# A change to a kernel

A Trainium2 kernel in raw Bass. Each change is traced through the code before it is run; then its result is given, and at the end why.

## The inputs

From the reference program:

~~~python
kernel_name = 'mk_flamingo_gated_d1_seqx_r4_2958f5'
~~~

The reference program's inputs, by name, type and shape:

~~~text
x: float32 [16, 256, 256]
ctx_1024: float32 [16, 256, 256]
g_xattn: float32 [1]
g_ffn: float32 [1]
L0_xattn_igate_w: float32 [8, 768]
L0_xattn_igate_b: float32 [8]
L0_xattn_fgate_w: float32 [8, 768]
L0_xattn_fgate_b: float32 [8]
L0_xattn_ln_scale: float32 [256]
L0_ffn_gate_w: float32 [256, 8]
L0_ffn_ew1: float32 [8, 256, 512]
L0_ffn_ew2: float32 [8, 256, 512]
L0_ffn_ew3: float32 [8, 512, 256]
L0_ffn_sw1: float32 [256, 512]
L0_ffn_sw2: float32 [256, 512]
L0_ffn_sw3: float32 [512, 256]
~~~

## The kernel

This version passes the check below. Parts that the changes do not touch are left out, as marked.

~~~python
from contextlib import ExitStack
import concourse.bass as bass
from concourse import mybir
F32 = mybir.dt.float32
F16 = mybir.dt.float16
BF16 = mybir.dt.bfloat16
I32 = mybir.dt.int32
U32 = mybir.dt.uint32
ALU = mybir.AluOpType
ACT = mybir.ActivationFunctionType
AX = mybir.AxisListType
P = 128
LN_EPS = 1e-5
# ... lines 14 to 19 stand in the diff
    if isinstance(value, int) and value <= 0:
        return
    eng.wait_ge(sem, value)
class Steps:
    def __init__(self, eng, sem, base=0):
        self.eng, self.sem, self.base, self.n = eng, sem, base, 0
    def then(self, instruction):
        instruction.then_inc(self.sem, 1)
        self.n += 1
        self.eng.wait_ge(self.sem, self.base + self.n)
def stepped(eng, unroll, total, step):
    for u in range(unroll):
        step(u, u, 0)
    with eng.Fori(1, total // unroll) as i:
        for u in range(unroll):
            step(unroll * i + u, u, i)
def looped(eng, unroll, first, end, step):
    with eng.Fori(0, (end - first) // unroll) as i:
        for u in range(unroll):
            step(unroll * i + (first + u), (first + u) % unroll, i + (first + u) // unroll)
def within(b, lag, batches):
    return not isinstance(b, int) or 0 <= b - lag < batches
def flamingo_block(nc, x, ctx_in, g_xattn, g_ffn, igate_w, igate_b, fgate_w, fgate_b, ln_scale,
                   gate_w, ew1, ew2, ew3, sw1, sw2, sw3, out):
# ... lines 44 to 50 stand in the diff
    TT = B * TPB
    C = D // P
    HPC = NH // C
    BH = B * NH
    DONE = TPB * (B - 3)
    assert BH == P and DH == 32 and HID == 4 * P and TPB == 2
    QK_SCALE = DH ** -0.5
    HSIDE = TPB * (NH // 2) * (DH + 1)
    KH = HID // P
# ... lines 60 to 64 left out
    ROW = 2 * D + 32
    es = ExitStack()
    with es:
        def sb(name, shape, dt, stack=es):
            return stack.enter_context(nc.sbuf_tensor(name, shape, dt))
        def sem(name):
            return es.enter_context(nc.semaphore(name))
# ... lines 72 to 74 left out
        qk = nc.dram_tensor("qk_split", [B, 2, 2, NH, DH, S], F16, kind="Internal").ap()
        slots = nc.dram_tensor("slots", [(NT + PADS) * P, ROW // 2], U32, kind="Internal").ap()
        am = nc.dram_tensor("gate_parts", [3, 2, BH, S], BF16, kind="Internal").ap()
        ident = sb("ident", [P, P], F32)
        ident_h = sb("ident_h", [P, P], F16)
        earlier = sb("earlier", [P, P], BF16)
        ones_b = sb("ones_b", [P, P], BF16)
        pad_row = sb("pad_row", [P, ROW // 2], U32)
        xs = sb("xs", [P, TT, D], F32)
        stage = sb("stage", [P, 2, PIECE], F32)
        half = sb("half", [P, TT], F32)
        small = sb("small", [P, 7, TT], F32)
        mean = sb("mean", [P, TT], F32)
        rstd = sb("rstd", [P, TT], F32)
        stats = sb("stats", [P, TT, 6], F32)
        gains = sb("gains", [P, 2], F32)
        gains_in = sb("gains_in", [P, 2], F32)
        ps = es.enter_context(nc.psum_tensor("ps", [P, 8, 512], F32))
        early = ExitStack()
        with early:
# ... lines 95 to 101 stand in the diff
            gw_tmp = sb("gw_tmp", [P, C, 2 * NH], F32, early)
# ... lines 103 to 108 stand in the diff
            lf = sb("lf", [P, S], F32, early)
            cs = sb("cs", [P, S], F32, early)
            am32 = sb("am32", [P, 2, S], F32, early)
            am_r = sb("am_r", [P, 2, S], F32, early)
            am_p = sb("am_p", [P, 3, 2, S], BF16, early)
# ... lines 114 to 135 stand in the diff
        xr = xr_w[:].bitcast(F16)
        xt = sb("xt", [P, 2, 2 * D], F16)
        slot_i = sb("slot_i", [P, TOP, TT], U32)
        tile_e = sb("tile_e", [P, NT], I32)
        pad_slot = sb("pad_slot", [P, PADS], U32)
        normal_rows = ExitStack()
        with normal_rows:
            xn = sb("xn", [P, 4, D], F32, normal_rows)
        act_g = sb("act_g", [P, HID], F32)
        hid = sb("hid", [P, HID], F32)
        hid_t = sb("hid_t", [P, 2, HID], F16)
        y = sb("y", [P, 2, D], F32)
        row_t = [xt[:, 0], xt[:, 1], hid_t[:, 0], hid_t[:, 1]]
        routing = ExitStack()
        with routing:
            rg = sb("rg", [P, C, E], F32, routing)
            rg16 = sb("rg16", [P, 2, C, E], F16, routing)
# ... lines 153 to 173 left out
        slot_xt = sb("slot_xt", [P, 4, 2 * C, P], F16)
        slot_meta = sb("slot_meta", [P, 4, ROW // 2 - D], U32)
        meta = xr_w[:, :, D:ROW // 2].bitcast(F32)
        gates_ps = ps[:, 4, :].rearrange("p (t g n) -> p t g n", t=TPB, g=2)
        x_in = [sem(f"x_in{u}") for u in range(4)]
        c_in = [sem(f"c_in{u}") for u in range(8)]
        gw_in, vec_in = sem("gw_in"), sem("vec_in")
        consts, pool_step, half_set = sem("consts"), sem("pool_step"), sem("half_set")
        gw_tr, gw_ready = sem("gw_tr"), sem("gw_ready")
        var_ready, rstd_ready = sem("var_ready"), sem("rstd_ready")
        qn_ready, q_tr, k_tr, hi_ready, lo_ready = (sem(n) for n in ("qn_ready", "q_tr", "k_tr", "hi_ready", "lo_ready"))
        split_out = [sem(f"split_out{u}") for u in range(4)]
        gates_done, v_ready = sem("gates_done"), sem("v_ready")
        g_copied, g_tr, exp_ready, ln_ready, nabs_ready = (
            sem(n) for n in ("g_copied", "g_tr", "exp_ready", "ln_ready", "nabs_ready"))
        nd_ready, en_ready, en_tr, en_tok = (sem(n) for n in ("nd_ready", "en_ready", "en_tr", "en_tok"))
        am_ready, am_out = sem("am_ready"), sem("am_out")
# ... lines 191 to 201 stand in the diff
        xn_ready, xhi_ready, xlo_ready, row_tr, row_copied, logits_done = (
            sem(n) for n in ("xn_ready", "xhi_ready", "xlo_ready", "row_tr", "row_copied", "logits_done"))
        lg_read, gap_ready, gap_exp, hot_ready, ranks_done = (
            sem(n) for n in ("lg_read", "gap_ready", "gap_exp", "hot_ready", "ranks_done"))
        routed, meta_set, scattered = sem("routed"), sem("meta_set"), sem("scattered")
        stage_in = [sem(f"stage_in{u}") for u in range(2)]
        slot_xt_in = [sem(f"slot_xt_in{u}") for u in range(4)]
        slot_meta_in = [sem(f"slot_meta_in{u}") for u in range(4)]
        piece_hi, piece_lo = sem("piece_hi"), sem("piece_lo")
        x_tr, xt_ready, up1, up2, silu, hid_ready, hid_tr, hid_hi, hid_lo, down_done = (
            sem(n) for n in ("x_tr", "xt_ready", "up1", "up2", "silu", "hid_ready", "hid_tr", "hid_hi", "hid_lo",
                             "down_done"))
        y_ready, y_out = sem("y_ready"), [sem(f"y_out{u}") for u in range(2)]
        ye_ready, add_turn, added = sem("ye_ready"), sem("add_turn"), sem("added")
        block = es.enter_context(nc.Block())
        @block.sync
        def _(sp):
            def load_x(b, u, i):
                wait_from(sp, x_in[u], 16 * i)
                sp.dma_start(xs[:, at(TPB * b, TPB)], x_v[:, at(TPB * b, TPB)]).then_inc(x_in[u], 16)
            def load_ctx(b, u, i):
                wait_from(sp, k_tr, b - 7)
                wait_from(sp, v_ready, b - 7)
                sp.dma_start(c_raw[:, u], c_v[:, at(TPB * b, TPB)]).then_inc(c_in[u], 16)
            stepped(sp, 4, B, load_x)
            stepped(sp, 8, B, load_ctx)
            for u in range(4):
                sp.wait_ge(split_out[u], 16 * (B // 4))
            def load_qk(b, u):
                for dst, which, parts in ((qs, 0, (0, 1, 0)), (ks, 1, (0, 0, 1))):
                    for r, part in enumerate(parts):
                        sp.dma_start(dst[DH * r:DH * (r + 1), u],
                                     qk[at(b), which, part].rearrange("o h d s -> d (o h) s")).then_inc(heads_in[u], 16)
            def load_gates(b, u):
                sp.dma_start(m_rows[0:3, u], am[:, 0, at(NH * b, NH), :]).then_inc(heads_in[u], 16)
                sp.dma_start(a_rows[3:6, u], am[:, 1, at(NH * b, NH), :]).then_inc(heads_in[u], 16)
            def load_heads(b, u, i):
                sp.wait_ge(s_ready, NH * (b - 1))
# ... lines 240 to 248 left out
            looped(sp, 2, 2, B, load_heads)
            def load_piece(src, slot):
                sp.dma_start(stage[:, slot], src).then_inc(stage_in[slot], 16)
# ... lines 252 to 257 left out
            sp.wait_ge(h_ready, NH // 2 * B)
            sp.wait_ge(residual_added, B)
# ... lines 260 to 281 left out
            slots_h = slots.bitcast(F16)
            def load_rows(k, u, i):
                wait_from(sp, up2, TT + k - 3)
                sp.dma_start_transpose(slot_xt[:, u], slots_h[at(P * k, P), 0:2 * D]).then_inc(slot_xt_in[u], 16)
                wait_from(sp, added, 16 * (k - 3))
                sp.dma_start(slot_meta[:, u], slots[at(P * k, P), D:ROW // 2]).then_inc(slot_meta_in[u], 16)
# ... lines 288 to 291 left out
            looped(sp, 4, 4, NT - 3, load_rows)
# ... lines 293 to 295 left out
        @block.gpsimd
        def _(pool):
# ... lines 298 to 306 left out
            nc.gpsimd.tensor_copy(ident_b[:], ident[:]).then_inc(consts, 1)
            order.then(nc.gpsimd.memset(earlier[:], 1.0))
            order.then(nc.gpsimd.affine_select(out=earlier[:], in_=earlier[:], compare_op=ALU.is_ge, fill=0.0,
                                               base=-1, pattern=[[1, P]], channel_multiplier=-1))
            nc.gpsimd.memset(ones_b[:], 1.0)
            order.then(nc.gpsimd.memset(pad_row[:], 0))
            nc.gpsimd.iota(pad_row[:, D + E:D + E + 1].bitcast(I32), pattern=[[0, 1]], base=TT * P,
                           channel_multiplier=1).then_inc(pad_set, 1)
# ... lines 315 to 356 stand in the diff
            def number(dst, columns, pattern, base):
                order.then(nc.gpsimd.iota(count_i[:, 0:columns], pattern=pattern, base=base, channel_multiplier=0))
                order.then(nc.gpsimd.tensor_copy(dst, count_i[:, 0:columns]))
            number(rev[:], E, [[-1, E]], E)
            number(thresh[:], TT, [[P, TT]], 0)
            number(count_f[:], NT, [[1, NT]], 0)
            order.then(nc.gpsimd.iota(count_i[:, 0:1], pattern=[[0, 1]], base=0, channel_multiplier=1))
# ... lines 364 to 369 left out
            nc.gpsimd.iota(xr_w[:, :, D + E:D + E + 1].bitcast(I32), pattern=[[P, TT], [0, 1]], base=0,
# ... lines 371 to 386 left out
            def add_rows(k, u, i):
# ... lines 388 to 390 left out
                nc.gpsimd.indirect_dma_start(
                    out=out, out_offset=bass.IndirectOffsetOnAxis(
                        ap=slot_meta[:, u, E:E + 1], axis=0),
                    in_=y[:, u % 2], in_offset=None, compute_op=ALU.add).then_inc(added, 16)
            for k in range(4):
                add_rows(k, k, 0)
            looped(pool, 4, 4, NT - 3, add_rows)
            for k in range(NT - 3, NT):
                add_rows(k, k % 4, k // 4)
        @block.scalar
        def _(act):
            act.dma_start(gw_rows[0:NH, :], igate_w).then_inc(gw_in, 16)
            act.dma_start(gw_rows[NH:2 * NH, :], fgate_w).then_inc(gw_in, 16)
            act.dma_start(gains_in[:, 0:1], g_xattn.unsqueeze(0).partition_broadcast(P)).then_inc(vec_in, 16)
            act.dma_start(gains_in[:, 1:2], g_ffn.unsqueeze(0).partition_broadcast(P)).then_inc(vec_in, 16)
            act.dma_start(ln_gain[:], ln_scale.unsqueeze(0).partition_broadcast(P)).then_inc(vec_in, 16)
            act.dma_start(bias[:, 0, :], igate_b.unsqueeze(0).partition_broadcast(P)).then_inc(vec_in, 16)
            act.dma_start(bias[:, 1, :], fgate_b.unsqueeze(0).partition_broadcast(P)).then_inc(vec_in, 16)
# ... lines 409 to 413 left out
                              split[:, u].rearrange("p w l c s -> p (w l) c s")).then_inc(split_out[u], 16)
            def high(b, u, i):
                p = u % 2
                wait_from(act, split_out[u % 4], 16 * (2 * i + u // 4))
                wait_from(act, gates_done, b - 3)
                act.wait_ge(q_tr, b + 1)
                nc.scalar.activation(split[:, u % 4, 0, 0], ps[:, p], ACT.Copy).then_inc(hi_ready, 1)
# ... lines 421 to 428 stand in the diff
            store_split(B - 1, 3)
            act.wait_ge(nabs_ready, 1)
            nc.scalar.activation(zt[:], zt[:], ACT.Exp).then_inc(exp_ready, 1)
            act.wait_ge(exp_ready, 1)
            nc.scalar.activation(zt[:], zt[:], ACT.Ln, bias=1.0).then_inc(ln_ready, 1)
            act.wait_ge(nd_ready, 1)
            nc.scalar.activation(en_h[:], nd[:], ACT.Exp, scale=-1.0).then_inc(en_ready, 1)
            def decays(n, q):
# ... lines 437 to 456 stand in the diff
                                     scale=W_SCALE).then_inc(piece_hi, 1)
            def copy_rows(n, u):
                act.wait_ge(row_tr, n + 1)
                wait_from(act, logits_done, n - 3)
                nc.scalar.activation(row_t[u % 4], ps[:, u % 4, 0:D].bitcast(F16), ACT.Copy).then_inc(row_copied, 1)
            def row_high(n, u, i):
                act.wait_ge(xn_ready, n + 1)
                nc.scalar.activation(xr[:, at(n), 0:D].rearrange("p o d -> p (o d)"), xn[:, u % 4],
                                     ACT.Copy).then_inc(xhi_ready, 1)
# ... lines 466 to 469 left out
            act.wait_ge(residual_added, B)
            for k in range(2):
                piece_high(k, k, 0)
            stepped(act, 8, TT, row_high)
# ... lines 474 to 476 left out
            def copy_x(n, p):
                act.wait_ge(x_tr, n + 1)
                wait_from(act, up2, n - 1)
                nc.scalar.activation(xt[:, p], ps[:, 7, 0:D].bitcast(F16), ACT.Copy).then_inc(xt_ready, 1)
            def gate_silu(n, p):
                act.wait_ge(up1, n + 1)
                wait_from(act, hid_ready, n)
                nc.scalar.activation(act_g[:], ps[:, p], ACT.Silu, scale=1.0 / W_SCALE).then_inc(silu, 1)
            def hid_high(n, p):
                act.wait_ge(hid_tr, n + 1)
                wait_from(act, down_done, n)
                nc.scalar.activation(hid_t[:, 0], ps[:, 4], ACT.Copy).then_inc(hid_hi, 1)
            def expert_y(k, u, i):
# ... lines 490 to 495 left out
                nc.scalar.activation(y[:, u % 2], ps[:, 5, 0:D], ACT.Copy,
                                     scale=slot_meta[:, u, 0:E].bitcast(F32)[:, at(e)]).then_inc(ye_ready, 1)
            def shared_step(n, p, half, with_piece=True):
# ... lines 499 to 502 left out
                if with_piece:
                    piece_high(n + 2, p, half + 1)
# ... lines 505 to 508 left out
            nc.scalar.activation(top[:, 4], top[:, 3], ACT.Exp, scale=1.0 / W_SCALE).then_inc(gap_exp, 1)
# ... lines 510 to 512 left out
            looped(act, 2, 3, PIECES - 2, shared_step)
            looped(act, 2, PIECES - 2, TT - 1, lambda n, p, half: shared_step(n, p, half, False))
# ... lines 515 to 522 left out
            looped(act, 4, 4, NT - 3, expert_step)
# ... lines 524 to 526 left out
        @block.vector
        def _(dve):
            order = Steps(dve, dve_step)
            def layer_stats(tiles):
# ... lines 531 to 538 left out
                nc.vector.tensor_scalar(s[:, 6], s[:, 4], LN_EPS, None, ALU.add).then_inc(var_ready, 1)
            def gate_weights():
# ... lines 541 to 543 left out
                order.then(nc.vector.tensor_scalar(gw_tmp[:], wt[:, 2:4], W_SCALE, None, ALU.mult))
                order.then(nc.vector.scalar_tensor_tensor(gw_sum[:, 1], wt[:, 4:6], W_SCALE, gw_tmp[:], ALU.mult,
                                                          ALU.add))
                order.then(nc.vector.tensor_copy(gw[:, :, 0], gw_sum[:]))
                nc.vector.tensor_tensor(gw[:, :, 1], gw_sum[:], gw[:, :, 0], ALU.subtract).then_inc(gw_ready, 1)
            def x_stats(b, u, i):
                dve.wait_ge(x_in[u], 16 * i + 16)
                for t in range(TPB):
                    last = nc.vector.bn_stats(stats[:, at(TPB * b + t)], xs[:, at(TPB * b + t)])
                last.then_inc(x_stats_done, 1)
            for first, end in ((0, B // 2), (B // 2, B)):
                looped(dve, 4, first, end, x_stats)
# ... lines 556 to 559 left out
            def queries(b, u, i):
                p = u % 2
                wait_from(dve, q_tr, b - 1)
                for t in range(TPB):
                    n = TPB * b + t
                    last = nc.vector.tensor_scalar(qn[:, p, t], xs[:, at(n)].rearrange("p o d -> p (o d)"),
                                                   mean[:, at(n)], rstd[:, at(n)], ALU.subtract, ALU.mult)
                last.then_inc(qn_ready, 1)
            def low(b, u, i):
                p = u % 2
                for w in range(2):
                    dve.wait_ge(hi_ready, 2 * b + w + 1)
                    nc.vector.tensor_tensor(split[:, u, w, 1].rearrange("p c s -> p (c s)"), ps[:, 2 * w + p],
                                            split[:, u, w, 0].rearrange("p c s -> p (c s)"),
                                            ALU.subtract).then_inc(lo_ready, 1)
# ... lines 575 to 581 left out
            looped(dve, 4, 4, B - 4, queries_and_low)
# ... lines 583 to 587 left out
            for g in range(2):
                for t in range(TPB):
                    last = nc.vector.scalar_tensor_tensor(
                        g_tok[:, t, g].rearrange("p (b h) -> p b h", h=NH),
                        gates_ps[:, t, g].rearrange("p (b h) -> p b h", h=NH), 1.0 / W_SCALE,
                        bias[:, g].unsqueeze(1).broadcast_to([P, B, NH]), ALU.mult, ALU.add)
            last.then_inc(g_copied, 1)
            dve.wait_ge(g_tr, 1)
            ig, fg = ps[:, 5, 0:S], ps[:, 5, S:2 * S]
            order.then(nc.vector.tensor_copy(zf[:], fg))
            order.then(nc.vector.scalar_tensor_tensor(zt[:], zf[:], -1.0, zf[:], ALU.mult, ALU.min))
            nc.vector.tensor_scalar(zf[:], zf[:], 0.0, None, ALU.min).then_inc(nabs_ready, 1)
            dve.wait_ge(ln_ready, 1)
            order.then(nc.vector.tensor_tensor(lf[:], zf[:], zt[:], ALU.subtract))
            order.then(nc.vector.tensor_tensor_scan(cs[:], ones[:], lf[:], 0.0, ALU.mult, ALU.add))
            order.then(nc.vector.tensor_tensor(am32[:, 1], ig, cs[:], ALU.subtract))
            order.then(nc.vector.tensor_tensor_scan(lf[:], am32[:, 1], am32[:, 1], -3e38, ALU.max, ALU.max))
            order.then(nc.vector.tensor_scalar(am32[:, 0], lf[:], -1.0, None, ALU.mult))
            order.then(nc.vector.tensor_copy(am_p[:, 0], am32[:]))
            order.then(nc.vector.tensor_tensor(am_r[:], am32[:], am_p[:, 0], ALU.subtract))
            order.then(nc.vector.tensor_copy(am_p[:, 1], am_r[:]))
            order.then(nc.vector.tensor_tensor(am32[:], am_r[:], am_p[:, 1], ALU.subtract))
            nc.vector.tensor_copy(am_p[:, 2], am32[:]).then_inc(am_ready, 1)
            nc.vector.tensor_tensor(nd[:], cs[:], lf[:], ALU.add).then_inc(nd_ready, 1)
            dve.wait_ge(en_tr, 1)
            nc.vector.tensor_scalar(en[:].rearrange("p t n -> p (t n)"), ps[:, 6, 0:S], DEN_EPS, None,
                                    ALU.add).then_inc(en_tok, 1)
            dve.wait_ge(en_tok, 1)
            dve.wait_ge(tanh_ready, 1)
# ... lines 617 to 628 stand in the diff
                h_ps = ps[:, 6 + side, 0:TPB * (NH // 2) * (DH + 1)].rearrange("p (t h e) -> p t h e", t=TPB, h=NH // 2)
                d_ps = ps[:, 6 + side, HSIDE:HSIDE + TPB * (NH // 2)].rearrange("p (t h) -> p t h", t=TPB)
                if part == 0:
                    dve.wait_ge(h_ready, 2 * (m + 1))
                    nc.vector.tensor_copy(den[:, side, 0], h_ps[:, :, :, DH]).then_inc(division, 1)
                elif part == 1:
                    dve.wait_ge(division, 4 * m + 1)
                    nc.vector.scalar_tensor_tensor(d_ps, h_ps[:, :, :, DH], -1.0, den[:, side, 0], ALU.mult,
                                                   ALU.max).then_inc(division, 1)
                elif part == 2:
                    dve.wait_ge(division, 4 * m + 2)
                    nc.vector.scalar_tensor_tensor(
                        den[:, side, 0], d_ps, DEN_EPS, en[:, :, at(NH * b + NH // 2 * side, NH // 2)],
                        ALU.add, ALU.max).then_inc(division, 1)
                else:
# ... lines 644 to 646 left out
                    h_sb = hbuf[:, at(TPB * b, TPB)].rearrange("p t (h d) -> p t h d", h=NH)
                    nc.vector.tensor_tensor(h_sb[:, :, NH // 2 * side:NH // 2 * (side + 1)], h_ps[:, :, :, 0:DH],
                                            den[:, side, 1].unsqueeze(3).broadcast_to([P, TPB, NH // 2, DH]),
                                            ALU.mult).then_inc(h_read, 1)
            def head_stats(b, slot):
                for t in range(TPB):
                    last = nc.vector.bn_stats(h_bn[:, slot, t], hbuf[:, at(TPB * b + t)].rearrange("p o d -> p (o d)"))
                last.then_inc(h_stats, 1)
            def head_mean_var(b, slot):
# ... lines 656 to 676 stand in the diff
            def mix_and_finish(b, u, i):
# ... lines 678 to 689 stand in the diff
                        if k == 1:
# ... lines 691 to 706 stand in the diff
            looped(dve, 2, 4, B, mix_and_finish)
            dve.wait_ge(x1_stats, B - 3)
            layer_stats(slice(0, DONE))
            for b in range(B, B + 3):
                mix_and_finish(b, b % 2, b // 2)
            def piece_low(k, slot):
                dve.wait_ge(piece_hi, k + 1)
                nc.vector.scalar_tensor_tensor(
                    w16[:, at(k), 1].rearrange("p o n -> p (o n)"), stage[:, slot], W_SCALE,
                    w16[:, at(k), 0].rearrange("p o n -> p (o n)"), ALU.mult, ALU.subtract).then_inc(piece_lo, 1)
            dve.wait_ge(x1_stats, B)
            layer_stats(slice(DONE, TT))
            dve.wait_ge(rstd_ready, 3)
            def row_low(n, u):
                dve.wait_ge(xhi_ready, n + 1)
                nc.vector.tensor_tensor(xr[:, at(n), D:2 * D].rearrange("p o d -> p (o d)"), xn[:, u % 4],
                                        xr[:, at(n), 0:D].rearrange("p o d -> p (o d)"), ALU.subtract).then_inc(xlo_ready, 1)
            def normalise(n, u, i):
# ... lines 725 to 727 left out
                nc.vector.tensor_scalar(xn[:, u % 4], xs[:, at(n)].rearrange("p o d -> p (o d)"), mean[:, at(n)],
                                        rstd[:, at(n)], ALU.subtract, ALU.mult).then_inc(xn_ready, 1)
                if not isinstance(n, int) or n > 1:
                    row_low(n - 2, (u - 2) % 4)
                if isinstance(n, int) and n == 3:
                    dve.wait_ge(rg_in, 16 * C)
                    order.then(nc.vector.tensor_scalar(rg16[:, 0], rg[:], W_SCALE, None, ALU.mult))
                    nc.vector.scalar_tensor_tensor(rg16[:, 1], rg[:], W_SCALE, rg16[:, 0], ALU.mult,
                                                   ALU.subtract).then_inc(rg_ready, 1)
                if isinstance(n, int) and n in (5, 7):
                    piece_low((n - 5) // 2, (n - 5) // 2)
            stepped(dve, 8, TT, normalise)
# ... lines 740 to 744 left out
            by_tile = lambda a: a.unsqueeze(2).broadcast_to([P, TT, E])
            by_expert = lambda a: a.unsqueeze(1).broadcast_to([P, TT, E])
            nc.vector.tensor_copy(lg[:].rearrange("p t e -> p (t e)"), ps[:, 6, 0:TT * E]).then_inc(lg_read, 1)
            dve.wait_ge(lg_read, 1)
            def pick(k, values, best):
                order.then(nc.vector.tensor_reduce(top[:, best], values[:], AX.X, ALU.max))
                order.then(nc.vector.tensor_tensor(tmp[:], values[:], by_tile(top[:, best]), ALU.is_equal))
                order.then(nc.vector.tensor_tensor(tmp[:], tmp[:], by_expert(rev[:]), ALU.mult))
# ... lines 753 to 755 left out
            order.then(nc.vector.scalar_tensor_tensor(lg[:], hot[:, 0], -3e38, lg[:], ALU.mult, ALU.add))
            pick(1, lg, 1)
            nc.vector.tensor_tensor(hot_b[:], hot[:, 0], hot[:, 1], ALU.add).then_inc(hot_ready, 1)
            nc.vector.tensor_tensor(top[:, 3], top[:, 1], top[:, 0], ALU.subtract).then_inc(gap_ready, 1)
            def softmax_weights():
                dve.wait_ge(gap_exp, 1)
                order.then(nc.vector.tensor_scalar(top[:, 5], top[:, 4], 1.0, None, ALU.add))
                order.then(nc.vector.reciprocal(top[:, 6], top[:, 5]))
                order.then(nc.vector.tensor_scalar(top[:, 6], top[:, 6], gains[:, 1:2], None, ALU.mult))
                order.then(nc.vector.tensor_tensor(top[:, 7], top[:, 4], top[:, 6], ALU.mult))
            def expert_weights():
                order.then(nc.vector.tensor_tensor(tmp[:], hot[:, 0], by_tile(top[:, 6]), ALU.mult))
                order.then(nc.vector.tensor_tensor(pos[:], hot[:, 1], by_tile(top[:, 7]), ALU.mult))
                dve.wait_ge(meta_set, 1)
                nc.vector.tensor_tensor(meta[:, :, 0:E], tmp[:], pos[:], ALU.add).then_inc(meta_set, 1)
            def routing_ranks():
                dve.wait_ge(ranks_done, 1)
                before = ps[:, 6, 0:TT * E].rearrange("p (t e) -> p t e", e=E)
                totals = ps[:, 6, TT * E:2 * TT * E].rearrange("p (t e) -> p t e", e=E)
                for e in range(E):
                    last = nc.vector.tensor_tensor_scan(cum[:, :, e], ones_t[:], totals[:, :, e], 0.0, ALU.mult, ALU.add)
                order.then(last)
                order.then(nc.vector.tensor_tensor(pos[:], cum[:], totals, ALU.subtract))
# ... lines 779 to 811 left out
            def hid_product(n, p):
# ... lines 813 to 815 left out
                nc.vector.tensor_tensor(hid[:], act_g[:], ps[:, 2 + p], ALU.mult).then_inc(hid_ready, 1)
            def hid_low(n, p):
                dve.wait_ge(hid_hi, n + 1)
                nc.vector.tensor_tensor(hid_t[:, 1], ps[:, 4], hid_t[:, 0], ALU.subtract).then_inc(hid_lo, 1)
            def shared_y(n, p, half):
                dve.wait_ge(down_done, n + 1)
                wait_from(dve, y_out[p], 16 * half)
                nc.vector.scalar_tensor_tensor(y[:, p], ps[:, 5, 0:D], gains[:, 1:2],
                                               xs[:, at(n)].rearrange("p o d -> p (o d)"),
                                               ALU.mult, ALU.add).then_inc(y_ready, 1)
# ... lines 826 to 857 left out
        @block.tensor
        def _(pe):
            pe.wait_ge(consts, 1)
            pe.wait_ge(gw_in, 32)
            for k in range(6):
                last = nc.tensor.transpose(ps[:, 5, 2 * NH * k:2 * NH * (k + 1)], gw_rows[:, P * k:P * (k + 1)],
# ... lines 864 to 866 left out
            def gate_products(b, u):
                pe.wait_ge(lo_ready, 2 * b + 2)
                for t in range(TPB):
                    terms = [(w, l, c, g) for w in range(2) for c in range(C) for l, g in ((0, 0), (0, 1), (1, 0))]
                    for k, (w, l, c, g) in enumerate(terms):
                        last = nc.tensor.matmul(gates_ps[:, t, :, at(NH * b, NH)], split[:, u, w, l, c, P * t:P * (t + 1)],
                                                gw[:, w, g, c, :].rearrange("p (g h) -> p g h", g=2),
                                                start=k == 0, stop=k == len(terms) - 1)
                last.then_inc(gates_done, 1)
            def turn(b, u, i):
                p = u % 2
                wait_from(pe, lo_ready, 2 * b - 2)
                for done, src, bank in ((q_tr, qn[:, p], p), (k_tr, c_raw[:, u], 2 + p)):
                    if bank < 2:
# ... lines 881 to 883 left out
                    for t in range(TPB):
                        for c in range(C):
                            last = nc.tensor.transpose(ps[:, bank, S * c + P * t:S * c + P * (t + 1)],
                                                       src[:, t, P * c:P * (c + 1)], ident[:])
                    last.then_inc(done, 1)
                if not isinstance(b, int) or b > 0:
                    gate_products(b - 1, (u - 1) % 4)
            stepped(pe, 8, B, turn)
            gate_products(B - 1, 3)
            pe.wait_ge(g_copied, 1)
            for g in range(2):
                for t in range(TPB):
                    last = nc.tensor.transpose(ps[:, 5, S * g + P * t:S * g + P * (t + 1)], g_tok[:, t, g, :], ident[:])
            last.then_inc(g_tr, 1)
            pe.wait_ge(en_ready, 1)
            for t in range(TPB):
                last = nc.tensor.transpose(ps[:, 6, P * t:P * (t + 1)], en_h[:, P * t:P * (t + 1)], ident[:])
            last.then_inc(en_tr, 1)
            pe.wait_ge(consts, 2)
            pe.wait_ge(v_ready, B)
# ... lines 904 to 906 left out
            def exponents(b, u, turn, pair):
                n, q = NH // 2 * b + pair, pair % 2
                if pair == 0:
                    pe.wait_ge(heads_in[u], 8 * 16 * (turn + 1))
                wait_from(pe, decay_ready, n - 1)
                for j in range(2):
                    h = 2 * pair + j
                    bank = ps[:, 2 * q + j]
                    nc.tensor.matmul(bank[:, 0:S], a_rows[:, u, h, 0:P], m_rows[:, u, h, :], start=True, stop=False,
                                     skip_group_check=True)
                    nc.tensor.matmul(bank[:, S:S + P], a_rows[:, u, h, P:S], m_rows[:, u, h, P:S], start=False,
                                     stop=False, skip_group_check=True)
                    for k in (0, 2):
                        last = nc.tensor.matmul(bank[:, P * k:P * (k + 1)], ident_b[:], causal[:], start=False,
                                                stop=True, skip_group_check=True)
                last.then_inc(arg_ready, 1)
            def scores(b, u, pair):
                n = NH // 2 * b + pair
                for j in range(2):
                    h = 2 * pair + j
                    wait_from(pe, c_ready, 2 * n - 1 + j)
                    nc.tensor.matmul(ps[:, 4 + j, 0:S], ks[:, u, h, 0:P], qs[:, u, h, :], start=True, stop=True)
                    nc.tensor.matmul(ps[:, 4 + j, S:S + P], ks[:, u, h, P:S], qs[:, u, h, P:S], start=True,
# ... lines 930 to 948 stand in the diff
                    ahead = (b, u, i, pair + 1) if pair < NH // 2 - 1 else None if last else (b + 1, 1 - u, i + u, 0)
                    if ahead:
                        exponents(*ahead)
                    if pair >= 2 or not first:
                        heads(b if pair >= 2 else b - 1, (pair - 2) % (NH // 2))
                    if ahead:
                        scores(ahead[0], ahead[1], ahead[3])
# ... lines 956 to 964 left out
            for pair in (2, 3):
                heads(B - 1, pair)
            SPLIT = ((0, 0), (0, 1), (1, 0))
            def transpose_rows(bank, src):
                view = ps[:, bank, 0:D].bitcast(F16)
# ... lines 970 to 972 left out
            def logits(n, u):
                pe.wait_ge(row_copied, n + 1)
                terms = [(c, a, g) for c in range(C) for a, g in SPLIT]
                for k, (c, a, g) in enumerate(terms):
                    last = nc.tensor.matmul(ps[:, 6, at(E * n, E)], row_t[u][:, D * a + P * c:D * a + P * (c + 1)],
                                            rg16[:, g, c, :], start=k == 0, stop=k == len(terms) - 1)
                last.then_inc(logits_done, 1)
            def row_turn(n, u, i):
                pe.wait_ge(xlo_ready, n + 1)
                wait_from(pe, row_copied, n - 3)
                transpose_rows(u % 4, xr[:, at(n), 0:2 * D].rearrange("p o d -> p (o d)")).then_inc(row_tr, 1)
# ... lines 984 to 987 left out
            stepped(pe, 8, TT, row_turn)
            for n in (TT - 2, TT - 1):
                logits(n, n % 4)
            def ranks():
                pe.wait_ge(hot_ready, 1)
                pe.wait_ge(lg_read, 1)
                nc.tensor.matmul(ps[:, 6, 0:TT * E], earlier[:], hot_b[:].rearrange("p t e -> p (t e)"), start=True,
                                 stop=True)
                nc.tensor.matmul(ps[:, 6, TT * E:2 * TT * E], ones_b[:], hot_b[:].rearrange("p t e -> p (t e)"), start=True,
# ... lines 997 to 1000 left out
            def turn_own(n):
                turn_x(n, xr[:, at(n), 0:2 * D].rearrange("p o d -> p (o d)"))
            def up(n, p, piece, x_t):
                wait_from(pe, hid_ready, n - 1)
                for m, done in ((0, up1), (1, up2)):
                    terms = [(c, a, g) for c in range(C) for a, g in SPLIT]
                    for k, (c, a, g) in enumerate(terms):
                        w = w16[:, at(piece + m), g, HID * c:HID * (c + 1)].rearrange("p o n -> p (o n)")
                        last = nc.tensor.matmul(ps[:, 2 * m + p], x_t[:, D * a + P * c:D * a + P * (c + 1)], w,
                                                start=k == 0, stop=k == len(terms) - 1)
                    last.then_inc(done, 1)
            def down(n, p, piece):
                pe.wait_ge(hid_lo, n + 1)
                terms = [(c, a, g) for c in range(KH) for a, g in SPLIT]
                for k, (c, a, g) in enumerate(terms):
                    w = w16[:, at(piece + 2), g, D * c:D * (c + 1)].rearrange("p o n -> p (o n)")
                    last = nc.tensor.matmul(ps[:, 5, 0:D], hid_t[:, a, P * c:P * (c + 1)], w,
                                            start=k == 0, stop=k == len(terms) - 1)
# ... lines 1019 to 1100 left out
~~~

## The check

Each version is built for the chip and then run in the instruction-level simulator with its race detector on. The run must end, and the outputs must be finite and agree with the reference within bounds. A version can fail by a data race, a semaphore race, a deadlock, NaN or inf, wrong values, a read of memory that it has not written, or a refusal by the build. The simulator fills memory that was never written with NaN and refuses most reads of bytes that still belong to an earlier tile. The race detector takes semaphore waits and drains, with what follows from them, as order. Queue order serves between TensorE's matmuls and transposes, except in the row-tile case below; on another engine it does not order a compute instruction's write after an earlier compute instruction's read, whatever the distance. It also counts as data races, when nothing orders them, two engines on one PSUM bank and 32-partition quadrant, reads included; two matmuls from different row tiles of one tiling mode into one bank and quadrant; and two Pool instructions in which different Q7 cores both read or both write the same 16 partitions, the cores being counted from each operand's start partition. A wait on an engine's compute instruction covers its earlier compute instructions. Most reads of SBUF or PSUM bytes last written under another tensor's name are refused, padding included.

## Change 1, to the kernel above

~~~diff
--- before.py
+++ after.py
@@ -14,6 +14,7 @@
 DEN_EPS = 1e-6
 MASKED = -1e30
 W_SCALE = 64.0
+BF16_ONES = 0x3F803F80
 def at(n, count=1):
     return bass.ds(n, count)
 def wait_from(eng, sem, value):
@@ -44,7 +45,7 @@
     B, S, D = x.shape
     NH = igate_w.shape[0]
     DH = D // NH
-    VW = DH + 2
+    VW = DH + 1
     E = gate_w.shape[1]
     HID = ew1.shape[2]
     TPB = S // P
@@ -95,7 +96,7 @@
             ln_gain = sb("ln_gain", [P, D], F32, early)
             ident_b = sb("ident_b", [P, P], BF16, early)
             causal = sb("causal", [P, P], BF16, early)
-            v_ext = sb("v_ext", [P, 2, TT, NH, VW], F16, early)
+            v_ext = sb("v_ext", [P, TT, NH, VW], F32, early)
             gw_rows = sb("gw_rows", [2 * NH, 3 * D], F32, early)
             gw_sum = sb("gw_sum", [P, 2, C, 2 * NH], F32, early)
             gw = sb("gw", [P, 2, 2, C, 2 * NH], F16, early)
@@ -103,6 +104,8 @@
             split = sb("split", [P, 4, 2, 2, C, S], F16, early)
             g_tok = sb("g_tok", [P, TPB, 2, BH], F32, early)
             bias = sb("bias", [P, 2, NH], F32, early)
+            eps = sb("eps", [P, TPB], F32, early)
+            minus = sb("minus", [P, TPB], F32, early)
             ones = sb("ones", [P, S], F32, early)
             zf = sb("zf", [P, S], F32, early)
             zt = sb("zt", [P, S], F32, early)
@@ -114,22 +117,21 @@
             nd = sb("nd", [P, S], F32, early)
             en_h = sb("en_h", [P, S], F32, early)
             en = sb("en", [P, TPB, BH], F32, early)
-            ks = sb("ks", [3 * DH, 2, NH, S], F16, early)
-            qs = sb("qs", [3 * DH, 2, NH, S], F16, early)
-            a_rows = sb("a_rows", [6, 2, NH, S], BF16, early)
-            m_rows = sb("m_rows", [6, 2, NH, S], BF16, early)
+            ks = sb("ks", [P, 2, NH, S], F16, early)
+            qs = sb("qs", [P, 2, NH, S], F16, early)
+            a_rows = sb("a_rows", [P, 2, NH, S], BF16, early)
+            m_rows = sb("m_rows", [P, 2, NH, S], BF16, early)
             loading = ExitStack()
             with loading:
                 c_raw = sb("c_raw", [P, 8, TPB, D], F32, loading)
                 qn = sb("qn", [P, 2, TPB, D], F32, loading)
             decay = sb("decay", [P, 2, 2, 3 * P], F32, early)
-            cmat = sb("cmat", [P, 2, 2, 3 * P], F32, early)
-            c16 = sb("c16", [P, NH // 2, 2, 2, 3 * P], F16, early)
+            cmat = sb("cmat", [P, NH // 2, 2, 3 * P], F32, early)
             den = sb("den", [P, 2, 2, TPB, NH // 2], F32, early)
             h_bn = sb("h_bn", [P, 2, TPB, 6], F32, early)
             h_mv = sb("h_mv", [P, 2, TPB, 2], F32, early)
             h_scale = sb("h_scale", [P, 2, TPB], F32, early)
-            eps = sb("eps", [P, TPB], F32, early)
+            h_shift = sb("h_shift", [P, 2, TPB], F32, early)
             hbuf = sb("hbuf", [P, TT, D], F32, early)
         w16 = sb("w16", [P, PIECES, 2, PIECE], F16)
         xr_w = sb("xr", [P, TT, ROW // 2], U32)
@@ -191,11 +193,11 @@
         dve_step, x_stats_done, division, residual_added = (
             sem(n) for n in ("dve_step", "x_stats_done", "division", "residual_added"))
         heads_in = [sem(f"heads_in{u}") for u in range(2)]
-        arg_ready, s_ready, decay_ready, c_ready, c_hi, c_lo, h_ready, h_read = (
-            sem(n) for n in ("arg_ready", "s_ready", "decay_ready", "c_ready", "c_hi", "c_lo", "h_ready", "h_read"))
-        gain_set, v_hi = sem("gain_set"), sem("v_hi")
-        h_stats, h_mv_ready, h_var, h_rstd, h_gained, x1_stats = (
-            sem(n) for n in ("h_stats", "h_mv_ready", "h_var", "h_rstd", "h_gained", "x1_stats"))
+        arg_ready, s_ready, decay_ready, c_ready, h_ready, h_read = (
+            sem(n) for n in ("arg_ready", "s_ready", "decay_ready", "c_ready", "h_ready", "h_read"))
+        gain_set = sem("gain_set")
+        h_stats, h_mv_ready, h_var, h_std, h_rstd, h_normal, h_gained, x1_stats = (
+            sem(n) for n in ("h_stats", "h_mv_ready", "h_var", "h_std", "h_rstd", "h_normal", "h_gained", "x1_stats"))
         tanh_ready = sem("tanh_ready")
         pad_set, pad_out = sem("pad_set"), sem("pad_out")
         rg_in, rg_ready, numbers = sem("rg_in"), sem("rg_ready"), sem("numbers")
@@ -315,42 +317,44 @@
             nc.gpsimd.memset(eps[:], LN_EPS)
             nc.gpsimd.memset(half[:], -0.5).then_inc(half_set, 1)
             pool.wait_ge(half_set, 1)
-            nc.gpsimd.memset(a_rows[:], 1.0)
-            nc.gpsimd.memset(m_rows[:], 1.0)
-            nc.gpsimd.memset(v_ext[:, 0, :, :, DH:VW], 1.0)
-            nc.gpsimd.memset(v_ext[:, 1, :, :, DH:VW], 0.0).then_inc(consts, 1)
+            order.then(nc.gpsimd.memset(a_rows[:].bitcast(U32), 0))
+            order.then(nc.gpsimd.memset(a_rows[0:6].bitcast(U32), BF16_ONES))
+            order.then(nc.gpsimd.memset(m_rows[:].bitcast(U32), 0))
+            order.then(nc.gpsimd.memset(m_rows[0:6].bitcast(U32), BF16_ONES))
+            order.then(nc.gpsimd.memset(ks[3 * DH:P].bitcast(U32), 0))
+            order.then(nc.gpsimd.memset(qs[3 * DH:P].bitcast(U32), 0))
+            nc.gpsimd.memset(minus[:], -1.0)
+            nc.gpsimd.memset(v_ext[:, :, :, DH:VW], 1.0).then_inc(consts, 1)
             def reciprocal_root(n, tiles):
                 pool.wait_ge(var_ready, n)
                 nc.gpsimd.tensor_tensor(rstd[:, tiles], small[:, 6, tiles], half[:, tiles], ALU.pow).then_inc(rstd_ready, 1)
             reciprocal_root(1, slice(0, TT // 2))
             reciprocal_root(2, slice(TT // 2, TT))
-            def values(b, u, i):
-                v = c_raw[:, u].rearrange("p t (h d) -> p t h d", h=NH)
-                v_high, v_low = (v_ext[:, k, at(TPB * b, TPB), :, 0:DH] for k in range(2))
-                pool.wait_ge(v_hi, b + 1)
-                nc.gpsimd.tensor_tensor(v_low, v, v_high, ALU.subtract).then_inc(v_ready, 1)
-            stepped(pool, 8, B, values)
             pool.wait_ge(pad_set, 1)
             pool.dma_start(out[TT * P:TT * P + P, :], pad_row[:, 0:D].bitcast(F32)).then_inc(pad_out, 16)
-            def mixed_low(b, u, i):
-                for pair in range(NH // 2):
-                    if within(b, 0, B):
-                        pool.wait_ge(c_hi, NH // 2 * b + pair + 1)
-                        nc.gpsimd.tensor_tensor(c16[:, pair, 1], cmat[:, pair % 2], c16[:, pair, 0],
-                                                ALU.subtract).then_inc(c_lo, 1)
-                    if pair == 1 and within(b, 2, B):
-                        head_scale(b - 2, u)
-            def head_scale(b, slot):
+            def scale(b, slot):
                 pool.wait_ge(h_mv_ready, b + 1)
+                nc.gpsimd.tensor_tensor(h_shift[:, slot], h_mv[:, slot, :, 0], minus[:], ALU.mult)
                 nc.gpsimd.tensor_tensor(h_scale[:, slot], h_mv[:, slot, :, 1], eps[:], ALU.add).then_inc(h_var, 1)
                 pool.wait_ge(h_var, b + 1)
-                nc.gpsimd.tensor_tensor(h_scale[:, slot], h_scale[:, slot], half[:, 0:TPB], ALU.pow).then_inc(h_rstd, 1)
-            for b in range(2):
-                mixed_low(b, b, 0)
-            looped(pool, 2, 2, B, mixed_low)
-            mixed_low(B, 0, 0)
+                nc.gpsimd.tensor_tensor(h_scale[:, slot], h_scale[:, slot], half[:, 0:TPB], ALU.pow).then_inc(h_std, 1)
+                pool.wait_ge(h_std, b + 1)
+                nc.gpsimd.tensor_tensor(h_shift[:, slot], h_shift[:, slot], h_scale[:, slot], ALU.mult).then_inc(h_rstd, 1)
+            def residual(b):
+                h_n, x_n = (a[:, at(TPB * b, TPB)] for a in (hbuf, xs))
+                pool.wait_ge(h_normal, b + 1)
+                nc.gpsimd.tensor_tensor(h_n, h_n, ln_gain[:].unsqueeze(1).broadcast_to([P, TPB, D]),
+                                        ALU.mult).then_inc(h_gained, 1)
+                pool.wait_ge(h_gained, b + 1)
+                nc.gpsimd.tensor_tensor(x_n, x_n, h_n, ALU.add).then_inc(residual_added, 1)
+            def scale_and_add(b, u, i):
+                scale(b, u)
+                residual(b)
+            pool.wait_ge(gain_set, 1)
+            looped(pool, 2, 0, B - 2, scale_and_add)
+            scale_and_add(B - 2, 0, 0)
             reciprocal_root(3, slice(0, DONE))
-            mixed_low(B + 1, 1, 0)
+            scale_and_add(B - 1, 1, 0)
             pool.wait_ge(h_ready, NH // 2 * B)
             pool.wait_ge(residual_added, B)
             reciprocal_root(4, slice(DONE, TT))
@@ -421,8 +425,8 @@
                 act.wait_ge(k_tr, b + 1)
                 nc.scalar.activation(split[:, u % 4, 1, 0], ps[:, 2 + p], ACT.Copy).then_inc(hi_ready, 1)
                 act.wait_ge(c_in[u], 16 * i + 16)
-                nc.scalar.activation(v_ext[:, 0, at(TPB * b, TPB), :, 0:DH],
-                                     c_raw[:, u].rearrange("p t (h d) -> p t h d", h=NH), ACT.Copy).then_inc(v_hi, 1)
+                nc.scalar.activation(v_ext[:, at(TPB * b, TPB), :, 0:DH],
+                                     c_raw[:, u].rearrange("p t (h d) -> p t h d", h=NH), ACT.Copy).then_inc(v_ready, 1)
                 if not isinstance(b, int) or b > 0:
                     store_split(b - 1, (u - 1) % 4)
             stepped(act, 8, B, high)
@@ -437,20 +441,23 @@
                 act.wait_ge(arg_ready, n + 1)
                 wait_from(act, c_ready, 2 * (n - 1))
                 nc.scalar.activation(decay[:, q], ps[:, 2 * q:2 * q + 2, 0:3 * P], ACT.Exp).then_inc(decay_ready, 1)
-            def mixed_high(n, pair):
-                act.wait_ge(c_ready, 2 * n + 2)
-                wait_from(act, h_ready, n - 3)
-                nc.scalar.activation(c16[:, pair, 0], cmat[:, pair % 2], ACT.Copy).then_inc(c_hi, 1)
-            def decays_and_high(b, u, i):
+            def normal_heads(b, slot):
+                act.wait_ge(h_rstd, b + 1)
+                for t in range(TPB):
+                    h_n = hbuf[:, at(TPB * b + t)].rearrange("p o d -> p (o d)")
+                    last = nc.scalar.activation(h_n, h_n, ACT.Identity, bias=h_shift[:, slot, t:t + 1],
+                                                scale=h_scale[:, slot, t:t + 1])
+                last.then_inc(h_normal, 1)
+            def decays_and_normal(b, u, i):
                 for pair in range(NH // 2):
-                    n = NH // 2 * b + pair
-                    decays(n, pair % 2)
-                    if within(b, 0 if pair else 1, B):
-                        mixed_high(n - 1, (pair - 1) % (NH // 2))
+                    decays(NH // 2 * b + pair, pair % 2)
+                    if pair == 2 and within(b, 2, B):
+                        normal_heads(b - 2, u)
             for b in range(2):
-                decays_and_high(b, b, 0)
-            looped(act, 2, 2, B, decays_and_high)
-            mixed_high(NH // 2 * B - 1, NH // 2 - 1)
+                decays_and_normal(b, b, 0)
+            looped(act, 2, 2, B, decays_and_normal)
+            for b in range(B - 2, B):
+                normal_heads(b, b % 2)
             def piece_high(k, slot, turn):
                 act.wait_ge(stage_in[slot], 16 * turn + 16)
                 nc.scalar.activation(w16[:, at(k), 0].rearrange("p o n -> p (o n)"), stage[:, slot], ACT.Copy,
@@ -617,12 +624,13 @@
             order.then(nc.vector.tensor_scalar(gains[:, 1:2], gains[:, 1:2], W_SCALE ** -2, None, ALU.mult))
             nc.vector.tensor_scalar(ln_gain[:], ln_gain[:], gains[:, 0:1], None, ALU.mult).then_inc(gain_set, 1)
             dve.wait_ge(gain_set, 1)
-            def mix(n, q, j):
+            def mix(n, pair, j):
+                q = pair % 2
                 if j == 0:
                     dve.wait_ge(decay_ready, n + 1)
-                    wait_from(dve, c_lo, n - 1)
+                    wait_from(dve, h_ready, n - 3)
                 dve.wait_ge(s_ready, 2 * n + j + 1)
-                nc.vector.scalar_tensor_tensor(cmat[:, q, j], ps[:, 4 + j, 0:3 * P], QK_SCALE, decay[:, q, j],
+                nc.vector.scalar_tensor_tensor(cmat[:, pair, j], ps[:, 4 + j, 0:3 * P], QK_SCALE, decay[:, q, j],
                                                ALU.mult, ALU.mult).then_inc(c_ready, 1)
             def divide(b, side, part):
                 m = 2 * b + side
@@ -656,21 +664,9 @@
                 for t in range(TPB):
                     last = nc.vector.bn_aggr(h_mv[:, slot, t], h_bn[:, slot, t])
                 last.then_inc(h_mv_ready, 1)
-            def gain(b, slot):
-                dve.wait_ge(h_mv_ready, b + 1)
-                for t in range(TPB):
-                    h_n = hbuf[:, at(TPB * b + t)].rearrange("p o d -> p (o d)")
-                    nc.vector.scalar_tensor_tensor(h_n, h_n, h_mv[:, slot, t, 0:1], ln_gain[:], ALU.subtract,
-                                                   ALU.mult).then_inc(h_gained, 1)
-            def residual(b, slot, t):
-                dve.wait_ge(h_gained, TPB * b + t + 1)
+            def residual_stats(b, t):
                 if t == 0:
-                    dve.wait_ge(h_rstd, b + 1)
-                h_n, x_n = (a[:, at(TPB * b + t)].rearrange("p o d -> p (o d)") for a in (hbuf, xs))
-                done = nc.vector.scalar_tensor_tensor(x_n, h_n, h_scale[:, slot, t:t + 1], x_n, ALU.mult, ALU.add)
-                if t == TPB - 1:
-                    done.then_inc(residual_added, 1)
-            def residual_stats(b, t):
+                    dve.wait_ge(residual_added, b + 1)
                 done = nc.vector.bn_stats(stats[:, at(TPB * b + t)], xs[:, at(TPB * b + t)])
                 if t == TPB - 1:
                     done.then_inc(x1_stats, 1)
@@ -678,12 +674,10 @@
                 for k in range(NH):
                     if k == 1 and within(b, 2, B):
                         dve.wait_ge(h_read, 2 * (b - 1))
-                    if k == 1 and within(b, 3, B):
-                        dve.wait_ge(residual_added, b - 2)
                     if k == 2 and within(b, 2, B):
                         dve.wait_ge(h_stats, b - 1)
                     if within(b, 0, B):
-                        mix(NH // 2 * b + k // 2, k // 2 % 2, k % 2)
+                        mix(NH // 2 * b + k // 2, k // 2, k % 2)
                     if within(b, 1, B):
                         divide(b - 1, k // 4, k % 4)
                     if within(b, 2, B):
@@ -691,16 +685,10 @@
                             head_stats(b - 2, u)
                         if k == 2:
                             head_mean_var(b - 2, u)
+                    if within(b, 3, B):
+                        if k == 3:
+                            residual_stats(b - 3, 0)
                         if k == 5:
-                            gain(b - 2, u)
-                        if k == 7:
-                            residual(b - 2, u, 0)
-                        if k == 7:
-                            residual(b - 2, u, 1)
-                    if within(b, 3, B):
-                        if k == 1:
-                            residual_stats(b - 3, 0)
-                        if k == 3:
                             residual_stats(b - 3, 1)
             for b in range(4):
                 mix_and_finish(b, b % 2, b // 2)
@@ -930,19 +918,18 @@
                                      stop=True).then_inc(s_ready, 1)
             def heads(b, pair):
                 n, side = NH // 2 * b + pair, pair // 2
-                pe.wait_ge(c_lo, n + 1)
+                pe.wait_ge(c_ready, 2 * n + 2)
                 if pair % 2 == 0:
                     wait_from(pe, h_read, 2 * b + side - 1)
                 bank = ps[:, 6 + side, 0:TPB * (NH // 2) * (DH + 1)].rearrange("p (t h e) -> p t h e", t=TPB, h=NH // 2)
                 for j in range(2):
                     h = 2 * pair + j
                     for t, blocks in ((0, ((0, 0),)), (1, ((1, 0), (2, 1)))):
-                        terms = [(block, kt, a, g) for block, kt in blocks for a, g in ((0, 0), (0, 1), (1, 0))]
-                        for k, (block, kt, a, g) in enumerate(terms):
+                        for k, (block, kt) in enumerate(blocks):
                             last = nc.tensor.matmul(
-                                bank[:, t, h % (NH // 2), :], c16[:, pair, a, j, P * block:P * (block + 1)],
-                                v_ext[:, g, at(TPB * b + kt), h, 0:DH + 1].rearrange("p o e -> p (o e)"),
-                                start=k == 0, stop=k == len(terms) - 1)
+                                bank[:, t, h % (NH // 2), :], cmat[:, pair, j, P * block:P * (block + 1)],
+                                v_ext[:, at(TPB * b + kt), h, :].rearrange("p o e -> p (o e)"),
+                                start=k == 0, stop=k == len(blocks) - 1)
                 last.then_inc(h_ready, 1)
             def attend(b, u, i, first=False, last=False):
                 for pair in range(NH // 2):
~~~

### Trace

1. Hunks in order.
 - `BF16_ONES` is added, and `VW` goes from 34 to 33.
 - `v_ext` becomes one F32 copy. `eps` moves ahead of `loading`, and `minus` is new.
 - `ks`, `qs`, `a_rows` and `m_rows` take 128 partitions. `cmat` gets four pair slots, `c16` goes, `h_shift` is new.
 - Semaphores `c_hi`, `c_lo` and `v_hi` go; `h_std` and `h_normal` come.
 - Pool: new memsets, `values`/`mixed_low` removed, `scale`/`residual` added.
 - ACT: writes `v_ext` with `v_ready`; `mixed_high` becomes `normal_heads`.
 - DVE: `mix` uses `cmat[pair]`; `gain` and `residual` go; `residual_stats` waits for itself.
 - PE: `heads` uses F32 operands and waits on `c_ready`.

2. Space. B=16, NH=8, D=256, TT=32. `v_ext` goes from 34816 to 33792 B per partition. `cmat` plus `c16` go from 18432 to 12288 B. The widened row tensors cost nothing, because the bytes were reserved on all partitions already. `early` shrinks, so no later tensor gains an overlap with it by growth.

3. Do new overlaps arise with `c_raw`/`qn` (16384+4096 B)? `decay`+`cmat` now end at 18432, so `den`, the small tensors and the start of `hbuf` lie over `qn`. Their writers are DVE and Pool in the attention phase. DVE starts only after `s_ready`, so PE has finished every `qn` transpose. Each is written under its own name before it is read: `hbuf` by the division, `h_shift` by `scale`. `eps` and `minus`, memset early, sit before `loading`, which is why the move matters.

4. Pool memsets. `a_rows[:]` is zeroed and then `[0:6]` set, each through `order.then`, which waits. `ks[3 * DH:P]` starts at partition 96, so the counted cores are 0 and 1, where a start-0 memset uses cores 6 and 7 there. The waits of `order.then` surround both such memsets, and `half_set` covers what came before. The value 0x3F803F80 has set bits from 29 down to 7, 23 bits, so even a path through fp32 keeps it exact; both bf16 halves are 1.0.

5. Are all 128 contraction rows defined? `load_qk` fills rows 0–95 of `ks`/`qs`, and 96–127 are zero. `load_gates` fills `m_rows[0:3]` and `a_rows[3:6]`; the other rows under 6 are ones and rows 6–127 zero. No NaN enters. The DMAs follow the memsets: Pool's `rstd_ready` comes after them and leads through DVE queries (their wait line is left out) to `split_out`, awaited by SP. PE waits `consts` 2, the last memset.

6. `v_ext`: ACT writes columns 0:32, the memset column 32, so bytes are disjoint. `v_ready` now comes from ACT. SP reuses a `c_raw` slot for b after `v_ready` b-7, meaning batch b-8 was copied. PE waits `v_ready` 16.

7. `cmat` reuse. `mix(n, pair, 0)` waits `h_ready` n-3, so heads n-4, the last reader of that slot, is done. At n=4 this is 1; at n=63 it is 60. For n=4b+2 the needed heads(b-1,2) is issued in PE's pair 0 turn of b; for 4b+3, in pair 1. DVE reaches those mixes at k=4 and k=6, and the heads depend only on earlier mixes. No cycle there. `heads` waits `c_ready` 2n+2, both j writes.

8. PE operands are both F32, 128×128 against 128×33, into one bank. `start` is on each group's first matmul and groups run one after another, so clearing the bank's bits, which leaves data in place, harms no open sum. Bank reuse still waits `h_read`.

9. `scale` on Pool. Is `minus` ordered before its read? Pool waits `h_mv_ready`, which follows heads, which follow `consts` 2, raised after the `minus` memset. `h_shift` = -mean precedes the add whose `h_var` is awaited, so that wait covers it. The pow waits `h_var`, the last product `h_std`. ACT waits `h_rstd`. The next `scale` rewrites a slot only after `residual` waited `h_normal`, so ACT's reads are over.

10. Arithmetic: Identity gives h·r − mean·r; Pool multiplies by `ln_gain`, already scaled by tanh and ordered by `gain_set`, and adds to `xs`. This equals the old formula. The `[P,1]` scale and bias are legal pointer operands of ACTIVATE in the Trainium skill's ScalarE page.

11. In-place `hbuf`: ACT writes after DVE's `bn_stats` read it? `h_stats` is awaited before `bn_aggr`, whose `h_mv_ready` reaches ACT through Pool. Yes.

12. Removed DVE waits. `gain` used to wait `h_mv_ready`. Does `head_stats(b-2)` now overwrite `h_bn` unordered against `bn_aggr(b-4)`? Iteration b-1 at k=3 waits `residual_added` b-3, so residual(b-4) is done, which had waited `h_mv_ready` b-3. For b=4 that is iteration 3, value 1. The same wait covers Pool's read of `h_mv` before `head_mean_var` rewrites it.

13. Does ACT stall DVE for ever? In iteration b ACT waits at pair 2, after `decays(4b+2)`, for `h_rstd` b-1. That needs `head_mean_var(b-2)` at DVE's k=2, which needs only pair 1's decay. Pool is free after residual(b-3), served by ACT in iteration b-1. DVE's k=3 wait, `residual_added` b-2, needs just that residual. No circle.

14. Tail. Pool's loop does b=0..13 in seven trips, then 14, then `reciprocal_root(3)`, then 15. `var_ready` 3 follows DVE's `x1_stats` 13, reached by b=15. Iterations 16 and 17 give `h_mv_ready` 15 and 16; ACT's last two `normal_heads` serve them; iteration 18 reads batch 15. Slots are b mod 2 on all engines. Overlaid `w16`, `xn` and `xr` writes follow `residual_added` 16, directly or through `x1_stats`.

15. Weighing: no fault found. The riskiest new access is the `h_bn`/`h_mv` reuse without the old `h_mv_ready` wait, closed by `dve.wait_ge(residual_added, b + 1)`. Left-out lines keep some doubt. The forecast is a pass.

Verdict before the run: it passes the check (chance of passing: 84 in 100).

### Result

The version passed the check. It also gave the right result on a Trainium2 chip.

## Why change 1 passed

A near version read memory that it had not written, or went out of bounds:

~~~text
RuntimeError: Attempt to read data for sbuf tensor minus (id: 56) accessed memory that's potentially conflicting with
  - qn (line 70, 
~~~

From that version to this one:

~~~diff
--- before.py
+++ after.py
@@ -105,4 +105,6 @@
             g_tok = sb("g_tok", [P, TPB, 2, BH], F32, early)
             bias = sb("bias", [P, 2, NH], F32, early)
+            eps = sb("eps", [P, TPB], F32, early)
+            minus = sb("minus", [P, TPB], F32, early)
             ones = sb("ones", [P, S], F32, early)
             zf = sb("zf", [P, S], F32, early)
@@ -131,6 +133,4 @@
             h_scale = sb("h_scale", [P, 2, TPB], F32, early)
             h_shift = sb("h_shift", [P, 2, TPB], F32, early)
-            eps = sb("eps", [P, TPB], F32, early)
-            minus = sb("minus", [P, TPB], F32, early)
             hbuf = sb("hbuf", [P, TT, D], F32, early)
         w16 = sb("w16", [P, PIECES, 2, PIECE], F16)
~~~

The weakest place is `minus`, set once by `nc.gpsimd.memset(minus[:], -1.0)` before the loading phase and first read much later, in `scale`. It must outlive DVE's writes to `qn`.

`loading` holds `c_raw` (16384 B) and `qn` (4096 B), 20480 B in all, and the names declared after it reuse those bytes. `decay` (6144) plus the new `cmat` (12288) end at 18432. `den`, `h_bn`, `h_mv`, `h_scale` and `h_shift` add 288 B, giving 18720 without padding. The near version put `eps` and `minus` there, inside `qn`'s part, 16384 to 20480. The normalised queries overwrote the constants, and the message names the pair: a read of `minus` conflicting with `qn`.

Here `minus = sb("minus", [P, TPB], F32, early)` stands before `loading`, so nothing reuses its bytes while they are needed. The deciding rule comes from the message and the stated check: most reads of bytes last written under another name are refused, and this one was.

The kernel before the change could keep `eps` late: `decay`, `cmat` and `c16` took 24576 B, beyond the 20480. Removing `c16` took that distance away. The near version on a chip is not run; by the code, overwritten constants would likely give wrong values there too.

The trace in hindsight. The forecast was right. Step 3 decided it: it put `decay` plus `cmat` at 18432, saw that the small tensors fall on `qn`, and said of `eps` and `minus` that they "sit before `loading`, which is why the move matters". The near version's message confirms that.

Two clauses are incomplete, though both conclusions hold. Step 3 says that the writers over `qn` are DVE and Pool, but ACT also writes `hbuf`, in `normal_heads`, after the division and `scale`. Step 7 says that the heads depend only on earlier mixes, but `heads` also waits for `h_read`, for divisions that DVE does an iteration earlier. Step 15 names the `h_bn`/`h_mv` reuse as the riskiest access; the residual wait does close it, but the near run points at step 3's place. Step 5 rests partly on the left-out wait line before `queries`. The pass settles that doubt for the checker, and the chip's right result shows no harm in the run made.

To carry over. When a change shrinks or removes buffers that overlay a freed region, add up the new offsets and find every constant that was set early and is read late; it must be declared outside the bytes that the earlier phase still writes, or be set only after those writes and that phase's reads of the same bytes.
